# A change to a kernel

A Trainium2 kernel in raw Bass. Each change is traced through the code before it is run; then its result is given, and at the end why.

## The inputs

From the reference program:

~~~python
kernel_name = 'mk_conv_seq_d1_conv_nchw512_d5b107'
_drawn_inputs = setup_inputs
def setup_inputs(seed: int = 0):
    np.random.seed(seed)
    _w = jnp.asarray
    def _rec_inputs():
        import jax
        import jax.numpy as jnp
        _gk = jax.random.key(seed)
        x = 7.22e-05 + 1 * jax.random.normal(jax.random.fold_in(_gk, 1), (16, 512, 32, 32), jnp.float32)
        return x
    x = _rec_inputs()
    def _L0_conv_setup():
        import jax, jax.numpy as jnp
        import numpy as np
        NUM_HEADS = 8
        NUM_GROUPS = 32
        EPS = 1e-05
        def group_norm(x, scale, bias):
            b, c, t = x.shape
            xg = x.reshape(b, NUM_GROUPS, c // NUM_GROUPS, t)
            mean = xg.mean(axis=(2, 3), keepdims=True)
            var = xg.var(axis=(2, 3), keepdims=True)
            xn = ((xg - mean) * jax.lax.rsqrt(var + EPS)).reshape(b, c, t)
            return xn * scale[None, :, None] + bias[None, :, None]
        key = jax.random.key(seed)
        ks = jax.random.split(key, 3)
        b, c, h, w = (16, 512, 32, 32)
        x = jax.random.normal(ks[0], (b, c, h, w), dtype=jnp.float32)
        gn_scale = jnp.ones((c,), jnp.float32)
        gn_bias = jnp.zeros((c,), jnp.float32)
        w_qkv = jax.random.normal(ks[1], (3 * c, c), jnp.float32) * c ** (-0.5)
        b_qkv = jnp.zeros((3 * c,), jnp.float32)
        w_proj = jax.random.normal(ks[2], (c, c), jnp.float32) * c ** (-0.5)
        b_proj = jnp.zeros((c,), jnp.float32)
        return {'x': x, 'gn_scale': gn_scale, 'gn_bias': gn_bias, 'w_qkv': w_qkv, 'b_qkv': b_qkv, 'w_proj': w_proj, 'b_proj': b_proj}
    _L0_conv_all = _L0_conv_setup()
    _L0_conv_in = {k: v for k, v in _L0_conv_all.items() if k in ('gn_scale', 'gn_bias', 'w_qkv', 'b_qkv', 'w_proj', 'b_proj', )}
    del _L0_conv_all
    return {
        "x": x,
        "L0_conv_gn_scale": _L0_conv_in["gn_scale"],
        "L0_conv_gn_bias": _L0_conv_in["gn_bias"],
        "L0_conv_w_qkv": _L0_conv_in["w_qkv"],
        "L0_conv_b_qkv": _L0_conv_in["b_qkv"],
        "L0_conv_w_proj": _L0_conv_in["w_proj"],
        "L0_conv_b_proj": _L0_conv_in["b_proj"],
    }
def setup_inputs(seed=0):
    import zlib
    import numpy as np
    out = dict(_drawn_inputs(seed))
    spreads = {'L0_conv_gn_scale': (1.0, 0.545),
     'L0_conv_gn_bias': (0.0, 0.1),
     'L0_conv_b_qkv': (0.0, 0.1),
     'L0_conv_b_proj': (0.0, 0.1)}
    factors = {}
    for name, (base, spread) in spreads.items():
        noise = np.random.default_rng([zlib.crc32(name.encode()), seed]).standard_normal(out[name].shape)
        drawn = base * np.exp(spread * noise) if base else spread * noise
        out[name] = jnp.asarray(drawn.astype(out[name].dtype))
    for name, factor in factors.items():
        out[name] = (out[name] * factor).astype(out[name].dtype)
    return out
~~~

## The kernel

This version passes the check below. Parts that the changes do not touch are left out, as marked.

~~~python
from contextlib import ExitStack
import concourse.bass as bass
from concourse import mybir
F32 = mybir.dt.float32
F32R = mybir.dt.float32r
F16 = mybir.dt.float16
ALU = mybir.AluOpType
ACT = mybir.ActivationFunctionType
AX = mybir.AxisListType
B, C, T = 16, 512, 1024
HEADS, DH = 8, 64
GROUPS, EPS = 32, 1e-5
P = 128
KT = C // P
PAIRS = HEADS // 2
ITERS = B * PAIRS
NS = T // P
HALF = 512
QK_SCALE = float(DH) ** -0.25
XN_MAX = 128.0
V_RANGE = 32768.0
P_SHIFT = 4 * 0.6931471805599453
VW = 2 * DH + 2
OT_BANK = 3
PL_ON_DVE = (5,)
MAX_EARLY = [(tt, 0) for tt in range(NS // 2)]
MAX_ORDER = MAX_EARLY + [(tt, u) for tt in range(NS) for u in (0, 1) if (tt, u) not in MAX_EARLY]
def slots_of(i_static, x, tail, prep, xprep):
    y = 1 - x
    row_maxima = iter([("max", y, tt, u) for tt, u in MAX_ORDER] if prep else [])
    def maxima(n):
        return [u for _, u in zip(range(n), row_maxima)]
    if x == 0:
# ... lines 34 to 42 left out
        ]
    else:
        slots = [
            [("qk", y, 0)] * prep + [("proj", 4)] * tail,
            [("qk", y, 1)] * prep + [("proj", 5)] * tail,
            [("proj", 6)] * tail + maxima(2),
            maxima(2) + [("v", 0)] * prep + maxima(1),
            maxima(2) + [("v", 1)] * prep + maxima(1),
            maxima(4) + [("vt", 0)] * prep,
            maxima(4) + [("proj", 7)] * tail,
            [("m", y)] * prep,
        ]
    return slots
class Part:
    def __init__(self, base, first, last, tail, prep, xprep, steps=(0, 1)):
        self.base, self.first, self.last = base, first, last
        self.tail, self.prep, self.xprep, self.steps = tail, prep, xprep, steps
# ... lines 60 to 71 left out
    def number(self, i, u, x):
        return self.base + (i - self.first) * self.per + self.index[u, x]
    def start(self, i):
        return self.base + (i - self.first) * self.per
    def bank(self, u, x):
        return (self.base + self.index[u, x]) % 3
def parts_after(base):
    parts = []
    def add(first, last, **k):
        parts.append(Part(parts[-1].end if parts else base, first, last, **k))
    add(-1, -1, tail=False, prep=True, xprep=False, steps=(1,))
    add(0, 0, tail=False, prep=True, xprep=True)
    add(1, ITERS - PAIRS - 1, tail=True, prep=True, xprep=True)
    for i in range(ITERS - PAIRS, ITERS - 1):
        add(i, i, tail=True, prep=True, xprep=False)
    add(ITERS - 1, ITERS - 1, tail=True, prep=False, xprep=False)
    return parts
def attention_block(nc, x_in, gn_scale, gn_bias, w_qkv, b_qkv, w_proj, b_proj,
                    ident_in, group_in, mask_in, out, w_dram):
    ctx = ExitStack()
    def sb(name, shape, dt=F32):
        return ctx.enter_context(nc.sbuf_tensor(name, shape, dt))
    def sem(name):
        return ctx.enter_context(nc.semaphore(name))
    with ctx:
# ... lines 97 to 99 left out
        xs = sb("xs", [P, T])
        xn_h = sb("xn_h", [P, 2 * KT * T], F32R)
        xn_l = sb("xn_l", [P, 2 * KT * T], F32R)
# ... lines 103 to 109 left out
        v_f = sb("v_f", [P, T])
# ... lines 111 to 122 left out
        acc = sb("acc", [P, KT * T])
# ... lines 124 to 128 left out
        b_cols = sb("b_cols", [P, 16])
        dots = sb("dots", [P, 16])
        bn = sb("bn", [P, 12])
        mv = sb("mv", [P, 2])
        g_mean = sb("g_mean", [P, 1])
# ... lines 134 to 136 left out
        rstd = sb("rstd", [P, 1])
# ... lines 138 to 140 left out
        logits = ctx.enter_context(nc.psum_tensor("logits", [P, T], F32))
        o_ps = ctx.enter_context(nc.psum_tensor("o_ps", [P, 3 * HALF], F32))
        fill = [ctx.enter_context(nc.psum_tensor(f"fill{k}", [P, HALF], F32)) for k in range(3)]
        const_loaded = sem("const_loaded")
# ... lines 145 to 156 left out
        xs_in = sem("xs_in")
        acc_in = sem("acc_in")
# ... lines 159 to 179 left out
        y_done = sem("y_done")
        xn_hi = sem("xn_hi")
        xn_lo = sem("xn_lo")
# ... lines 183 to 186 left out
        waste = p_f[:, 6 * HALF:7 * HALF]
        wt_f = p_f[:, 7 * HALF:8 * HALF]
        st_h = [at_h[:, k * HALF:(k + 1) * HALF] for k in range(2)]
        st_l = [at_l[:, k * HALF:(k + 1) * HALF] for k in range(2)]
        NQK, NV, NP = HEADS, PAIRS, KT
        NW = NQK + NV + NP
        def w_rows(n):
            if n < NQK:
                r = n * 3 * DH
                return [(w_qkv[r:r + P, :], b_qkv[r:r + P], 0, P)]
            if n < NQK + NV:
                return [(w_qkv[r:r + DH, :], b_qkv[r:r + DH], x * DH, DH)
                        for x in range(2) for r in [(2 * (n - NQK) + x) * 3 * DH + 2 * DH]]
            r = (n - NQK - NV) * P
            return [(w_proj[r:r + P, :], b_proj[r:r + P], 0, P)]
        def w_loads(n):
            return len(w_rows(n))
        set_up = []
        for n in range(NW):
            set_up.append(("wt", n))
            if n >= NQK + NV:
                set_up.append(("pb", n - NQK - NV))
        first_x = len(set_up)
        for j in range(KT):
            set_up += [("mean", j), ("var", j)]
        number_of = {u: n for n, u in enumerate(set_up)}
        parts = parts_after(len(set_up))
        epilogue = parts[-1].end
        def for_parts(eng, body):
            for part in parts:
                if part.first == part.last:
                    body(part, part.first)
                else:
                    with eng.Fori(part.first, part.last + 1) as i:
                        body(part, i)
        def wait(eng, s, value):
            if isinstance(value, int) and value <= 0:
                return
            eng.wait_ge(s, value)
        def o_tile(tt, a, b):
            at = (tt // OT_BANK) * HALF + (tt % OT_BANK) * VW
            return o_ps[:, at + a:at + b]
        def o_tiles(a, b):
            return o_ps[:, :].rearrange("p (g w) -> p g w", g=3)[:, :, 0:OT_BANK * VW] \
                .rearrange("p g (t w) -> p g t w", t=OT_BANK)[:, :, :, a:b]
        def nine(t):
            return t[:, :].rearrange("p (g t d) -> p g t d", g=3, t=OT_BANK)
        def v_cols(x, a, b):
            return v_t[x][:, :].rearrange("p (s w) -> p s w", s=NS)[:, :, a:b]
        def xn_at(t, batch, j, a, n):
            return t[:, bass.ds((batch % 2) * (KT * T) + j * T + a, n)]
        def wait_low(eng, n, s):
            k, s4 = (n, s - 4) if s >= 4 else (n - 1, s + 4)
            on_dve = s4 in PL_ON_DVE
            same = [t for t in range(NS) if (t in PL_ON_DVE) == on_dve]
            count = k * len(same) + same.index(s4) + 1
            wait(eng, pl_dve if on_dve else pl_pool, count)
        def wait_low_of(eng, n, s):
            on_dve = s in PL_ON_DVE
            same = [t for t in range(NS) if (t in PL_ON_DVE) == on_dve]
            eng.wait_ge(pl_dve if on_dve else pl_pool, n * len(same) + same.index(s) + 1)
        def wait_apart(eng, s, value):
            if isinstance(value, int):
                return wait(eng, s, value)
            value = eng.to_reg(value)
            eng.wait_ge(const_set, 6 + CONST_DVE)
            eng.wait_ge(s, value)
        block = ctx.enter_context(nc.Block())
        @block.sync
        def _(eng):
            eng.dma_start(ident[:, :], ident_in).then_inc(const_loaded, 16)
            eng.dma_start(group_mean[:, :], group_in).then_inc(const_loaded, 16)
            eng.dma_start(own_tile[:, :], mask_in).then_inc(const_loaded, 16)
            eng.dma_start(gamma, gn_scale.rearrange("(a n) -> a n", a=1).to_broadcast([P, C])).then_inc(const_loaded, 16)
            eng.dma_start(beta, gn_bias.rearrange("(a n) -> a n", a=1).to_broadcast([P, C])).then_inc(const_loaded, 16)
            for n in range(NW):
                for _, bias, p0, k in w_rows(n):
                    eng.dma_start(b_cols[p0:p0 + k, n:n + 1], bias.rearrange("(p a) -> p a", a=1))\
                        .then_inc(const_loaded, 16)
            for n in range(NW):
                if n >= 2:
                    eng.wait_ge(fill_ready, number_of["wt", n - 2] + 1)
                for src, _, p0, k in w_rows(n):
                    eng.dma_start(raw[n % 2][p0:p0 + k, :], src).then_inc(w_loaded[n % 2], 16)
                if n == 3:
                    for o in range(KT):
                        eng.dma_start(acc[:, o * T:(o + 1) * T], x_in[0, o * P:(o + 1) * P, :])\
                            .then_inc(acc_in, 16)
                    eng.dma_start(xs[:, :], x_in[0, 0:P, :]).then_inc(xs_in, 16)
            for j in range(1, KT):
                eng.wait_ge(xn_lo, j)
                eng.dma_start(xs[:, :], x_in[0, j * P:(j + 1) * P, :]).then_inc(xs_in, 16)
            for k in range(2):
                eng.wait_ge(w_stored[k], 16 * NW)
            eng.dma_start(w_qk[0][:, :].bitcast(F32), w_dram[0, :, 0, :]).then_inc(wqk_in[0], 16)
            eng.dma_start(w_v[:, :].bitcast(F32), w_dram[0, :, 2, :]).then_inc(wv_in, 16)
            def loads(part, i, closes=False, more_x=True):
                if i_max(part) < ITERS - 1:
                    wait(eng, qk_hi, 4 * (2 * i + 1) + 4)
                    eng.dma_start(w_qk[1][:, :].bitcast(F32), w_dram[(i + 1) % PAIRS, :, 1, :]).then_inc(wqk_in[1], 16)
                if more_x:
                    wait(eng, xn_lo, KT + i + 1)
                    k = i + 1
                    eng.dma_start(xs[:, :], x_in[k // PAIRS + 1, bass.ds((k % PAIRS) * P, P), :])\
                        .then_inc(xs_in, 16)
                if i_max(part) < ITERS - 2:
                    wait(eng, qk_hi, 4 * (2 * i + 2) + 4)
                    eng.dma_start(w_qk[0][:, :].bitcast(F32), w_dram[(i + 2) % PAIRS, :, 0, :]).then_inc(wqk_in[0], 16)
                    wait(eng, vt_hi, 2 * (i + 1) + 1)
                    eng.dma_start(w_v[:, :].bitcast(F32), w_dram[(i + 2) % PAIRS, :, 2, :]).then_inc(wv_in, 16)
                if part.first >= 0:
                    if part.tail:
                        wait(eng, fill_ready, part.number(i, ("proj", 2 * KT - 1), 1) + 1)
                    eng.dma_start(w_p[:, :].bitcast(F32), w_dram[i % PAIRS, :, 3, :]).then_inc(wp_in, 16)
                if closes:
                    finish_batch(part, i)
            def i_max(part):
                return part.last
            def finish_batch(part, i):
# ... lines 306 to 311 left out
                for o in range(KT):
                    eng.wait_ge(acc_out, 16 * KT * b)
                    eng.dma_start(acc[:, o * T:(o + 1) * T], x_in[b, o * P:(o + 1) * P, :])\
                        .then_inc(acc_in, 16)
            main = parts[2]
            for part in parts:
# ... lines 318 to 334 left out
        def _(eng):
            eng.memset(minus_half[:, :], -0.5).then_inc(const_set, 1)
            eng.memset(p_shift[:, :], P_SHIFT).then_inc(const_set, 1)
            eng.memset(one_row[:, :], 1.0).then_inc(const_set, 1)
            for x in range(2):
                eng.memset(v_t[x][:, :], 1.0).then_inc(const_set, 1)
            eng.memset(p_bias[:, :], 0.0).then_inc(const_set, 1)
            def inverse_std(n, number):
                eng.wait_ge(fill_free, number + 1)
                wait(eng, y_done, n)
                eng.tensor_tensor(rstd[:, :], var_eps[:, :], minus_half[:, :], ALU.pow)\
                    .then_inc(rstd_done, 1)
            def norm_tile(n, batch, j):
                eng.wait_ge(xn_hi, n + 1)
                eng.tensor_tensor(xn_at(xn_l, batch, j, 0, T), xs[:, :],
                                  xn_at(xn_h, batch, j, 0, T).bitcast(F32), ALU.subtract)\
                    .then_inc(xn_lo, 1)
            eng.wait_ge(const_set, 6 + CONST_DVE)
            for j in range(KT):
                inverse_std(j, number_of["var", j])
                norm_tile(j, 0, j)
            def low_parts(i, x, s):
                g = (2 * i + x) * NS + s
                eng.wait_ge(ph_done, g + 1)
                wait(eng, pv_done, g - 3)
                r = (s % 4) * T
                eng.tensor_tensor(p_l[:, r:r + T], p_f[:, r:r + T], p_h[:, r:r + T], ALU.subtract)\
                    .then_inc(pl_pool, 1)
            def body(part, i):
                if part.first < 0:
                    return
                for x in range(2):
                    for s in range(NS):
                        if x == 0 and s == 1 and part.xprep:
                            inverse_std(i + KT, part.number(i, ("var",), 0))
                        if s not in PL_ON_DVE:
                            low_parts(i, x, s)
                        if x == 0 and s == 4 and part.xprep:
                            norm_tile(i + KT, i // PAIRS + 1, i % PAIRS)
            for_parts(eng, body)
        @block.scalar
        def _(eng):
            eng.wait_ge(const_set, 6 + CONST_DVE)
            for n in range(NW):
                u = number_of["wt", n]
# ... lines 380 to 383 left out
                if n < NQK:
                    eng.activation(st_h[n % 2], ps[:, :], ACT.Copy, scale=QK_SCALE).then_inc(wt_hi, 1)
                elif n < NQK + NV:
                    eng.activation(st_h[n % 2], ps[:, :], ACT.Copy).then_inc(wt_hi, 1)
                else:
                    o = n - NQK - NV
                    if o == 0:
                        eng.wait_ge(w_steps, W_STEPS)
                    if o >= 1:
                        eng.wait_ge(fill_ready, number_of["pb", o - 1] + 1)
                    eng.activation(wt_f, ps[:, :], ACT.Copy).then_inc(wt_raw, 1)
                    for k in range(KT):
                        a = eng.activation(st_h[n % 2][:, k * P:(k + 1) * P], ps[:, k * P:(k + 1) * P],
# ... lines 397 to 400 left out
                for part, st in enumerate((st_h, st_l)):
# ... lines 402 to 406 left out
                        src = st[n % 2].bitcast(F32)
                    else:
                        c = part * C + (n - NQK - NV) * P
                        dst = w_dram[:, :, 3, c:c + P].rearrange("k p c -> p k c")
                        src = st[n % 2].bitcast(F32).rearrange("p (k c) -> p k c", k=KT)
                    eng.dma_start(dst, src).then_inc(w_stored[n % 2], 16)
            def norm_tile(n, batch, j):
                wait_apart(eng, y_done, n + 1)
                eng.activation(xn_at(xn_h, batch, j, 0, T), xs[:, :], ACT.Copy).then_inc(xn_hi, 1)
            for j in range(KT):
                norm_tile(j, 0, j)
            def body(part, i):
                att = part.first >= 0
                for x in part.steps:
                    y = 1 - x
                    n = 2 * i + x
                    def high_parts(n, s):
                        g, r = n * NS + s, (s % 4) * T
                        eng.wait_ge(exp_done, g + 1)
                        wait(eng, pv_done, g - 3)
                        eng.activation(p_h[:, r:r + T], p_f[:, r:r + T], ACT.Copy).then_inc(ph_done, 1)
                    def second_k(half):
                        c = half * HALF
                        eng.wait_ge(qk_hi, 4 * (n + 1) + 2 * half + 2)
                        eng.activation(a_k[y][0:DH, c:c + HALF], a_k[y][DH:P, c:c + HALF].bitcast(F32),
                                       ACT.Copy).then_inc(k_copied, 1)
                    def of_unit(u):
                        ps = fill[part.bank(u, x)]
                        if u[0] in ("qk", "vt", "ot"):
                            wait_apart(eng, fill_ready, part.number(i, u, x) + 1)
                        if u[0] == "qk":
                            h, c = u[1], u[2] * HALF
                            head = (n + 1) % HEADS
                            for dst, to in ((a_q[h], 0), (a_k[h], DH)):
                                eng.activation(dst[to:to + DH, c:c + HALF], ps[to:to + DH, :],
                                               ACT.Identity,
                                               bias=qk_bias[to:to + DH, bass.ds(head, 1)])\
                                    .then_inc(qk_hi, 1)
                        elif u[0] == "vt":
                            eng.activation(v_cols(u[1], 0, DH),
                                           ps[:, :].rearrange("p (s d) -> p s d", s=NS), ACT.Copy)\
                                .then_inc(vt_hi, 1)
                        elif u[0] == "ot":
                            c = u[1] * HALF
                            eng.activation(at_h[:, c:c + HALF], ps[:, :], ACT.Copy).then_inc(at_hi, 1)
                    for s in range(NS):
                        units = part.slots[x][s]
# ... lines 454 to 479 left out
                            eng.dma_start(b_q[y][0:DH, :].bitcast(F32), a_q[y][0:DH, :].bitcast(F32))\
                                .then_inc(dup_q[y], 16)
                        if s == 0 and ("qk", y, 0) in units:
                            of_unit(("qk", y, 0))
                            second_k(0)
                        if x == 0 and s == 3 and part.xprep:
                            norm_tile(i + KT, i // PAIRS + 1, i % PAIRS)
            for_parts(eng, body)
            last = 2 * ITERS
            eng.wait_ge(pv_done, last * NS)
            eng.wait_ge(o_sum_done, last - 1)
            eng.wait_ge(r_done, last)
            eng.activation(nine(o_low), o_tiles(DH + 1, 2 * DH + 1), ACT.Copy).then_inc(o_low_done, 1)
            for h in range(2):
                u = epilogue + h
# ... lines 495 to 498 left out
        def _(eng):
            eng.memset(o_ps[:, :], 1.0).then_inc(const_set, 1)
            eng.wait_ge(const_set, 6 + 1)
            for x in range(2):
                for u in range(2):
                    eng.tensor_copy(b_k[x][DH:DH + NS, u * HALF:(u + 1) * HALF], one_row[DH:DH + NS, :])\
                        .then_inc(const_set, 1)
            eng.wait_ge(const_loaded, 16 * (5 + NW + NV))
            count = 0
            def step(a):
                nonlocal count
                count += 1
                a.then_inc(w_steps, 1)
                eng.wait_ge(w_steps, count)
            seen = [0, 0]
            for n in range(NW):
                w = raw[n % 2]
                seen[n % 2] += 16 * w_loads(n)
                eng.wait_ge(w_loaded[n % 2], seen[n % 2])
                if n < NQK + NV:
                    if n >= 2:
                        eng.wait_ge(fill_ready, number_of["wt", n - 2] + 1)
                    step(eng.tensor_tensor_reduce(out=waste, in0=w, in1=beta, scale=1.0, scalar=0.0,
                                                  op0=ALU.mult, op1=ALU.add, accum_out=dots[:, n:n + 1]))
# ... lines 523 to 556 left out
                    a.then_inc(fill_free, 1)
                    o = n - NQK - NV
                    u = number_of["pb", o]
                    eng.wait_ge(fill_ready, u + 1)
                    eng.tensor_scalar(p_bias[:, o:o + 1], fill[u % 3][:, 0:1], b_cols[:, n:n + 1],
                                      None, ALU.add).then_inc(fill_free, 1)
            def stats(n):
                eng.wait_ge(xs_in, 16 * (n + 1))
                for h in range(2):
                    a = eng.bn_stats(bn[:, 6 * h:6 * h + 6], xs[:, h * HALF:(h + 1) * HALF])
                a.then_inc(bn_done, 1)
                wait_apart(eng, bn_done, 2 * n + 1)
                eng.bn_aggr(mv[:, :], bn[:, :]).then_inc(bn_done, 1)
            def mean_unit(n, number, bank):
                eng.wait_ge(fill_ready, number + 1)
                eng.tensor_copy(g_mean[:, :], fill[bank][:, 0:1]).then_inc(fill_free, 1)
                eng.wait_ge(fill_free, number + 1)
                eng.tensor_tensor(dev[:, :], mv[:, 0:1], g_mean[:, :], ALU.subtract).then_inc(x_steps, 1)
                eng.wait_ge(x_steps, 3 * n + 1)
                eng.tensor_tensor(var_in[:, :], dev[:, :], dev[:, :], ALU.mult).then_inc(x_steps, 1)
                eng.wait_ge(x_steps, 3 * n + 2)
                eng.tensor_tensor(var_in[:, :], var_in[:, :], mv[:, 1:2], ALU.add).then_inc(x_steps, 1)
            def var_unit(n, number, bank):
                eng.wait_ge(fill_ready, number + 1)
                eng.tensor_scalar(var_eps[:, :], fill[bank][:, 0:1], EPS, None, ALU.add)\
                    .then_inc(fill_free, 1)
            def normalise(n):
                eng.wait_ge(rstd_done, n + 1)
                eng.tensor_scalar(xs[:, :], xs[:, :], g_mean[:, 0:1], rstd[:, 0:1],
                                  ALU.subtract, ALU.mult).then_inc(y_done, 1)
            for j in range(KT):
                stats(j)
                mean_unit(j, number_of["mean", j], number_of["mean", j] % 3)
                var_unit(j, number_of["var", j], number_of["var", j] % 3)
                normalise(j)
            def low_parts(n, s):
                g = n * NS + s
                eng.wait_ge(ph_done, g + 1)
                wait(eng, pv_done, g - 3)
                r = (s % 4) * T
                eng.tensor_tensor(p_l[:, r:r + T], p_f[:, r:r + T], p_h[:, r:r + T], ALU.subtract)\
                    .then_inc(pl_dve, 1)
            def row_sums(n):
                eng.wait_ge(pv_done, (n + 1) * NS)
                wait(eng, o_n_done, n)
                eng.reciprocal(r_sum[:, :].rearrange("p (g t a) -> p g t a", g=3, a=1),
                               o_tiles(DH, DH + 1)).then_inc(r_done, 1)
            def output(n):
                eng.wait_ge(o_low_done, n + 1)
                eng.tensor_tensor(nine(o_sum), o_tiles(0, DH), nine(o_low), ALU.add)\
                    .then_inc(o_sum_done, 1)
            def normed(n, x):
                eng.wait_ge(o_sum_done, n + 1)
                eng.wait_ge(r_done, n + 1)
                dst = o_n[:, :].rearrange("p (t c) -> p t c", t=NS)[:, :, x * DH:(x + 1) * DH]
                src = o_sum[:, 0:NS * DH].rearrange("p (t d) -> p t d", t=NS)
                rs = r_sum[:, 0:NS].rearrange("p (t a) -> p t a", a=1).to_broadcast([P, NS, DH])
                eng.tensor_tensor(dst, src, rs, ALU.mult).then_inc(o_n_done, 1)
            def attention_sum(u, number, bank, part, i, b):
                o, h = u[1] // 2, u[1] % 2
                eng.wait_ge(fill_ready, number + 1)
                if u[1] == 0:
                    eng.wait_ge(acc_in, 16 * KT * (b + 1))
                c = o * T + h * HALF
                p = (i - 1) % PAIRS
                eng.scalar_tensor_tensor(acc[:, c:c + HALF], fill[bank][:, :],
                                         p_bias[:, bass.ds(p * KT + o, 1)], acc[:, c:c + HALF],
                                         ALU.add, ALU.add).then_inc(fill_free, 1)
            def unit(part, i, x, u):
                n = 2 * i + x
                number, bank = part.number(i, u, x), part.bank(u, x)
                ps = fill[bank]
                if u[0] == "qk":
                    h, half = u[1], u[2]
                    c = half * HALF
                    head = (n + 1) % HEADS
                    eng.wait_ge(qk_hi, 4 * (n + 1) + 2 * half + 1)
                    eng.scalar_tensor_tensor(a_q[h][DH:P, c:c + HALF], ps[0:DH, :],
                                             qk_bias[0:DH, bass.ds(head, 1)],
                                             a_q[h][0:DH, c:c + HALF].bitcast(F32), ALU.add, ALU.subtract)\
                        .then_inc(q_lo, 1)
                    eng.wait_ge(qk_hi, 4 * (n + 1) + 2 * half + 2)
                    eng.scalar_tensor_tensor(b_k[h][0:DH, c:c + HALF], ps[DH:P, :],
                                             qk_bias[DH:P, bass.ds(head, 1)],
                                             a_k[h][DH:P, c:c + HALF].bitcast(F32), ALU.add, ALU.subtract)\
                        .then_inc(fill_free, 1)
                elif u[0] == "max":
                    _, h, tt, half = u
                    eng.wait_ge(fill_ready, number + 1)
                    if (tt, half) == MAX_ORDER[0]:
                        wait(eng, neg_done, n + 1)
                    eng.tensor_reduce(row_max[:, 2 * tt + half:2 * tt + half + 1], ps[:, :], AX.X, ALU.max)\
                        .then_inc(fill_free, 1)
                    if (tt, half) == MAX_ORDER[-1]:
                        eng.wait_ge(fill_free, number + 1)
                        eng.tensor_reduce(neg_max[:, :], row_max[:, :].rearrange("p (t h) -> p t h", h=2),
                                          AX.X, ALU.max, negate=True).then_inc(neg_done, 1)
                elif u[0] == "m":
                    h = u[1]
                    eng.wait_ge(fill_ready, number + 1)
                    src = ps[0:NS, 0:P].rearrange("j (a c) -> j a c", a=1).to_broadcast([NS, NS, P])
                    eng.tensor_tensor(b_q[h][DH:DH + NS, :].rearrange("j (a c) -> j a c", a=NS), src,
                                      own_tile[:, :].rearrange("j (a c) -> j a c", a=NS), ALU.mult)\
                        .then_inc(fill_free, 1)
                elif u[0] == "v":
                    eng.wait_ge(fill_ready, number + 1)
                    eng.tensor_copy(v_f[:, u[1] * HALF:(u[1] + 1) * HALF], ps[:, :]).then_inc(fill_free, 1)
                elif u[0] == "vt":
                    h = u[1]
                    eng.wait_ge(vt_hi, n + 2 if x == 0 else n + 2)
                    eng.tensor_tensor(v_cols(h, DH + 1, 2 * DH + 1),
                                      ps[:, :].rearrange("p (s d) -> p s d", s=NS),
                                      v_cols(h, 0, DH), ALU.subtract).then_inc(fill_free, 1)
                elif u[0] == "ot":
                    c = u[1] * HALF
                    eng.wait_ge(at_hi, 2 * (i - 1) + u[1] + 1)
                    eng.tensor_tensor(at_l[:, c:c + HALF], ps[:, :], at_h[:, c:c + HALF].bitcast(F32),
                                      ALU.subtract).then_inc(fill_free, 1)
                elif u[0] == "proj":
                    attention_sum(u, number, bank, part, i, (i - 1) // PAIRS)
                elif u[0] == "mean":
                    mean_unit(i + KT, number, bank)
                elif u[0] == "var":
                    var_unit(i + KT, number, bank)
            def body(part, i):
                att = part.first >= 0
                for x in part.steps:
                    n = 2 * i + x
                    for s in range(NS):
                        prev = NS - 1 if s == 0 else s - 1
                        first_step = part.first == 0 and x == 0
                        if x == 0 and s == 0 and part.xprep:
                            stats(i + KT)
                        units = part.slots[x][s]
                        if units[:1] == [("m", 1 - x)]:
                            unit(part, i, x, units[0])
                            units = units[1:]
                        if att and prev in PL_ON_DVE and not (s == 0 and first_step):
                            low_parts(n - 1 if s == 0 else n, prev)
                        if s == 1 and ("qk", 1 - x, 1) in units:
                            unit(part, i, x, units[0])
                            units = units[1:]
                        if units[:1] == [("var",)]:
                            unit(part, i, x, units[0])
                            units = units[1:]
                        if s == 1 and att and not first_step:
                            row_sums(n - 1)
                            if units:
                                unit(part, i, x, units[0])
                                units = units[1:]
                            output(n - 1)
                        for u in units:
                            unit(part, i, x, u)
                        if s == 1 and att and not first_step:
                            normed(n - 1, 1 - x)
                        if x == 0 and s == 2 and part.xprep:
                            normalise(i + KT)
            for_parts(eng, body)
            last = 2 * ITERS
            if NS - 1 in PL_ON_DVE:
                low_parts(last - 1, NS - 1)
            row_sums(last - 1)
            output(last - 1)
# ... lines 720 to 727 left out
                u = epilogue + 2 + k
                attention_sum(("proj", k), u, u % 3, None, ITERS, B - 1)
        @block.tensor
        def _(eng):
            def bank_free(number):
                wait(eng, fill_free, number - 2)
            eng.wait_ge(const_loaded, 16 * (5 + NW + NV))
            eng.wait_ge(const_set, 6 + CONST_DVE)
            for n in range(NW):
                u = number_of["wt", n]
                bank_free(u)
                if n < NQK + NV:
                    eng.wait_ge(w_scaled, n + 1)
# ... lines 741 to 758 left out
            def mean_unit(n, number, bank):
                bank_free(number)
                eng.wait_ge(bn_done, 2 * n + 2)
                eng.matmul(fill[bank][:, 0:1], group_mean[:, :], mv[:, 0:1], start=True, stop=True)\
                    .then_inc(fill_ready, 1)
            def var_unit(n, number, bank):
                bank_free(number)
                eng.wait_ge(x_steps, 3 * n + 3)
                eng.matmul(fill[bank][:, 0:1], group_mean[:, :], var_in[:, :], start=True, stop=True)\
                    .then_inc(fill_ready, 1)
# ... lines 769 to 771 left out
            def project(ps, w, batch, half, third):
                products = [(k, wp, xp) for k in range(KT) for wp, xp in ((0, xn_h), (0, xn_l), (1, xn_h))]
                n = len(products)
                for m in range(third * n // 3, (third + 1) * n // 3):
                    k, wp, xp = products[m]
                    c = wp * C + k * P
                    a = eng.matmul(ps[:, :], w[:, c:c + P], xn_at(xp, batch, k, half * HALF, HALF),
                                   start=m == 0, stop=m == n - 1)
                return a
            def out_product(u, bank):
                o, h = u[1] // 2, u[1] % 2
                c = h * HALF
                for m, (wp, ap) in enumerate(((0, at_h), (0, at_l), (1, at_h))):
                    a = eng.matmul(fill[bank][:, :], w_p[:, wp * C + o * P:wp * C + (o + 1) * P],
                                   ap[:, c:c + HALF], start=m == 0, stop=m == 2)
                a.then_inc(fill_ready, 1)
            def turn_output(u, bank):
                for k in range(4):
                    tt = 4 * u[1] + k
                    a = eng.transpose(fill[bank][:, k * P:(k + 1) * P], o_n[:, tt * P:(tt + 1) * P],
                                      ident[:, :])
                a.then_inc(fill_ready, 1)
            def unit(part, i, x, u):
                number, bank = part.number(i, u, x), part.bank(u, x)
                n = 2 * i + x
                ps = fill[bank]
                if u[0] == "mean":
                    return mean_unit(i + KT, number, bank)
                if u[0] == "var":
                    return var_unit(i + KT, number, bank)
                after = {("vt", 0): ("v", 1), ("proj", 0): ("ot", 1)}.get(u)
                due = part.index[u, x] - 2
                if after is not None:
                    due = max(due, part.index[after, x] + 1)
                (wait_apart if u[0] == "vt" else wait)(eng, fill_free, part.start(i) + due)
                if u[0] == "vt":
                    h = u[1]
                    r = h * DH
                    for s in range(NS):
                        a = eng.transpose(ps[:, s * DH:(s + 1) * DH], v_f[r:r + DH, s * P:(s + 1) * P],
                                          ident[r:r + DH, r:r + DH])
                    a.then_inc(fill_ready, 1)
                elif u[0] == "max":
                    _, y, tt, half = u
                    if (tt, half) == MAX_ORDER[0]:
                        eng.wait_ge(q_lo, 2 * (n + 1) + 1)
                        eng.wait_ge(k_copied, 2 * (n + 1) + 1)
                    if (tt, half) == MAX_ORDER[len(MAX_EARLY)]:
                        eng.wait_ge(q_lo, 2 * (n + 1) + 2)
                        eng.wait_ge(k_copied, 2 * (n + 1) + 2)
                    eng.matmul(ps[:, :], a_q[y][:, tt * P:(tt + 1) * P],
                               a_k[y][:, half * HALF:(half + 1) * HALF], start=True, stop=True)\
                        .then_inc(fill_ready, 1)
                elif u[0] == "m":
                    eng.wait_ge(neg_done, n + 2)
                    eng.transpose(ps[0:NS, 0:P], neg_max[:, :], ident[:, :]).then_inc(fill_ready, 1)
                elif u[0] == "ot":
                    if u[1] == 0:
                        eng.wait_ge(o_n_done, 2 * i)
                    turn_output(u, bank)
                elif u[0] == "proj":
                    if u[1] == 0:
                        eng.wait_ge(wp_in, 16 * i)
                    out_product(u, bank)
            def pieces_of(units):
                out = [(u, None) for u in units]
                for k, u in enumerate(units):
                    if u[0] in ("qk", "v"):
                        out[k] = (u, 2)
                        out.insert(max(0, k - 1), (u, 1))
                        out.insert(max(0, k - 2), (u, 0))
                        break
                return out
            def piece(part, i, x, u, third):
                if third is None:
                    unit(part, i, x, u)
                    return
                ps = fill[part.bank(u, x)]
                if u[0] == "qk":
                    w, pair, half, loaded = w_qk[u[1]], i + x, u[2], wqk_in[u[1]]
                else:
                    w, pair, half, loaded = w_v, i + 1, u[1], wv_in
                if third == 0:
                    wait(eng, fill_free, part.start(i) + part.index[u, x] - 2)
                    if half == 0:
                        eng.wait_ge(loaded, 16 * (pair + 1))
                        if u[:2] == ("qk", 0):
                            eng.wait_ge(xn_lo, KT * (pair // PAIRS) + KT)
                a = project(ps, w, pair // PAIRS, half, third)
                if third == 2:
                    a.then_inc(fill_ready, 1)
# ... lines 863 to 879 left out
            def values(n, x, s, first, end):
                g = n * NS + s
                if first == 0:
                    if s == 0:
                        wait(eng, o_sum_done, n)
                    wait_low_of(eng, n, s)
                r = (s % 4) * T
                v = v_t[x]
                for tt in range(first, end):
                    c = r + tt * P
                    eng.matmul(o_tile(tt, 0, DH + 1), p_l[:, c:c + P], v[:, s * VW:s * VW + DH + 1],
                               start=s == 0 and tt % OT_BANK == 0, stop=False, skip_group_check=True)
                    a = eng.matmul(o_tile(tt, 0, 2 * DH + 1), p_h[:, c:c + P], v[:, s * VW:s * VW + 2 * DH + 1],
                                   start=False, stop=s == NS - 1, skip_group_check=True)
                if end == NS:
                    a.then_inc(pv_done, 1)
            def body(part, i):
                att = part.first >= 0
                for x in part.steps:
                    n = 2 * i + x
                    for s in range(NS):
                        units = pieces_of(part.slots[x][s])
                        if not att:
                            for u in units:
                                piece(part, i, x, *u)
                            continue
                        pn, px, ps = (n, x, s - 2) if s >= 2 else (n - 1, 1 - x, NS - 2 + s)
                        has_values = not (part.first == 0 and x == 0 and s < 2)
                        done = 0 if has_values else NS
                        if s == 0 and has_values:
                            values(pn, px, ps, 0, NS)
                            done = NS
                        if s == 1:
                            for u in [u for u in units if u[0][0] in ("qk", "var")]:
                                piece(part, i, x, *u)
                            units = [u for u in units if u[0][0] not in ("qk", "var")]
                        scores(part, i, x, s)
                        if s == 1 and has_values:
                            values(pn, px, ps, 0, NS)
                            done = NS
                        for k, u in enumerate(units):
                            piece(part, i, x, *u)
                            upto = (k + 1) * NS // len(units)
                            if upto > done and not (s == 2 and k == 0):
                                values(pn, px, ps, done, upto)
                                done = upto
                        if done < NS:
                            values(pn, px, ps, done, NS)
# ... lines 928 to 941 left out
CONST_DVE = 1 + 4
_LOADS = [1] * HEADS + [2] * PAIRS + [1] * KT
W_SEEN = [16 * sum(_LOADS[m] for m in range(n % 2, n + 1, 2)) for n in range(len(_LOADS))]
W_STEPS = 2 * HEADS + 6 * PAIRS - 0
def kernel(x, L0_conv_gn_scale, L0_conv_gn_bias, L0_conv_w_qkv, L0_conv_b_qkv, L0_conv_w_proj,
# ... lines 947 to 968 left out
    args = [nc.dram_tensor(k, a.shape, F32, kind="ExternalInput").ap() for k, a in arrays.items()]
    out = nc.dram_tensor("out", (B, C, T), F32, kind="ExternalOutput").ap()
    w_dram = nc.dram_tensor("w_dram", (PAIRS, P, 4, 2 * C), F32, kind="Internal").ap()
# ... lines 972 to 975 left out
~~~

## The check

Each version is built for the chip and then run in the instruction-level simulator with its race detector on. The run must end, and the outputs must be finite and agree with the reference within bounds. A version can fail by a data race, a semaphore race, a deadlock, NaN or inf, wrong values, a read of memory that it has not written, or a refusal by the build. The simulator fills memory that was never written with NaN and refuses most reads of bytes that still belong to an earlier tile.

## Change 1, to the kernel above

~~~diff
--- before.py
+++ after.py
@@ -46,10 +46,10 @@
             [("qk", y, 0)] * prep + [("proj", 4)] * tail,
             [("qk", y, 1)] * prep + [("proj", 5)] * tail,
             [("proj", 6)] * tail + maxima(2),
-            maxima(2) + [("v", 0)] * prep + maxima(1),
-            maxima(2) + [("v", 1)] * prep + maxima(1),
-            maxima(4) + [("vt", 0)] * prep,
-            maxima(4) + [("proj", 7)] * tail,
+            maxima(2) + [("v", 0)] * prep + maxima(2),
+            maxima(2) + [("v", 1)] * prep + maxima(2),
+            maxima(2) + [("vt", 0)] * prep + maxima(1),
+            maxima(3) + [("proj", 7)] * tail,
             [("m", y)] * prep,
         ]
     return slots
@@ -190,23 +190,21 @@
         st_l = [at_l[:, k * HALF:(k + 1) * HALF] for k in range(2)]
         NQK, NV, NP = HEADS, PAIRS, KT
         NW = NQK + NV + NP
+        CONST_LOADS = 5 + 4
         def w_rows(n):
             if n < NQK:
                 r = n * 3 * DH
-                return [(w_qkv[r:r + P, :], b_qkv[r:r + P], 0, P)]
+                return [(w_qkv[r:r + P, :], 0, P)]
             if n < NQK + NV:
-                return [(w_qkv[r:r + DH, :], b_qkv[r:r + DH], x * DH, DH)
+                return [(w_qkv[r:r + DH, :], x * DH, DH)
                         for x in range(2) for r in [(2 * (n - NQK) + x) * 3 * DH + 2 * DH]]
             r = (n - NQK - NV) * P
-            return [(w_proj[r:r + P, :], b_proj[r:r + P], 0, P)]
-        def w_loads(n):
-            return len(w_rows(n))
+            return [(w_proj[r:r + P, :], 0, P)]
         set_up = []
         for n in range(NW):
             set_up.append(("wt", n))
             if n >= NQK + NV:
                 set_up.append(("pb", n - NQK - NV))
-        first_x = len(set_up)
         for j in range(KT):
             set_up += [("mean", j), ("var", j)]
         number_of = {u: n for n, u in enumerate(set_up)}
@@ -235,6 +233,8 @@
             return v_t[x][:, :].rearrange("p (s w) -> p s w", s=NS)[:, :, a:b]
         def xn_at(t, batch, j, a, n):
             return t[:, bass.ds((batch % 2) * (KT * T) + j * T + a, n)]
+        def first_y(j):
+            return (xs, v_f)[j % 2]
         def wait_low(eng, n, s):
             k, s4 = (n, s - 4) if s >= 4 else (n - 1, s + 4)
             on_dve = s4 in PL_ON_DVE
@@ -259,23 +259,23 @@
             eng.dma_start(own_tile[:, :], mask_in).then_inc(const_loaded, 16)
             eng.dma_start(gamma, gn_scale.rearrange("(a n) -> a n", a=1).to_broadcast([P, C])).then_inc(const_loaded, 16)
             eng.dma_start(beta, gn_bias.rearrange("(a n) -> a n", a=1).to_broadcast([P, C])).then_inc(const_loaded, 16)
-            for n in range(NW):
-                for _, bias, p0, k in w_rows(n):
-                    eng.dma_start(b_cols[p0:p0 + k, n:n + 1], bias.rearrange("(p a) -> p a", a=1))\
-                        .then_inc(const_loaded, 16)
+            of_head = b_qkv.rearrange("(n r) -> r n", n=HEADS)
+            of_pair = b_qkv.rearrange("(n x r) -> x r n", n=PAIRS, x=2)
+            eng.dma_start(b_cols[:, 0:NQK], of_head[0:P, :]).then_inc(const_loaded, 16)
+            for x in range(2):
+                eng.dma_start(b_cols[x * DH:(x + 1) * DH, NQK:NQK + NV], of_pair[x, 2 * DH:3 * DH, :])\
+                    .then_inc(const_loaded, 16)
+            eng.dma_start(b_cols[:, NQK + NV:NW], b_proj.rearrange("(n r) -> r n", n=NP))\
+                .then_inc(const_loaded, 16)
             for n in range(NW):
                 if n >= 2:
                     eng.wait_ge(fill_ready, number_of["wt", n - 2] + 1)
-                for src, _, p0, k in w_rows(n):
+                for src, p0, k in w_rows(n):
                     eng.dma_start(raw[n % 2][p0:p0 + k, :], src).then_inc(w_loaded[n % 2], 16)
                 if n == 3:
                     for o in range(KT):
                         eng.dma_start(acc[:, o * T:(o + 1) * T], x_in[0, o * P:(o + 1) * P, :])\
                             .then_inc(acc_in, 16)
-                    eng.dma_start(xs[:, :], x_in[0, 0:P, :]).then_inc(xs_in, 16)
-            for j in range(1, KT):
-                eng.wait_ge(xn_lo, j)
-                eng.dma_start(xs[:, :], x_in[0, j * P:(j + 1) * P, :]).then_inc(xs_in, 16)
             for k in range(2):
                 eng.wait_ge(w_stored[k], 16 * NW)
             eng.dma_start(w_qk[0][:, :].bitcast(F32), w_dram[0, :, 0, :]).then_inc(wqk_in[0], 16)
@@ -344,15 +344,15 @@
                 wait(eng, y_done, n)
                 eng.tensor_tensor(rstd[:, :], var_eps[:, :], minus_half[:, :], ALU.pow)\
                     .then_inc(rstd_done, 1)
-            def norm_tile(n, batch, j):
+            def norm_tile(n, batch, j, y):
                 eng.wait_ge(xn_hi, n + 1)
-                eng.tensor_tensor(xn_at(xn_l, batch, j, 0, T), xs[:, :],
+                eng.tensor_tensor(xn_at(xn_l, batch, j, 0, T), y[:, :],
                                   xn_at(xn_h, batch, j, 0, T).bitcast(F32), ALU.subtract)\
                     .then_inc(xn_lo, 1)
             eng.wait_ge(const_set, 6 + CONST_DVE)
             for j in range(KT):
                 inverse_std(j, number_of["var", j])
-                norm_tile(j, 0, j)
+                norm_tile(j, 0, j, first_y(j))
             def low_parts(i, x, s):
                 g = (2 * i + x) * NS + s
                 eng.wait_ge(ph_done, g + 1)
@@ -370,7 +370,7 @@
                         if s not in PL_ON_DVE:
                             low_parts(i, x, s)
                         if x == 0 and s == 4 and part.xprep:
-                            norm_tile(i + KT, i // PAIRS + 1, i % PAIRS)
+                            norm_tile(i + KT, i // PAIRS + 1, i % PAIRS, xs)
             for_parts(eng, body)
         @block.scalar
         def _(eng):
@@ -410,11 +410,11 @@
                         dst = w_dram[:, :, 3, c:c + P].rearrange("k p c -> p k c")
                         src = st[n % 2].bitcast(F32).rearrange("p (k c) -> p k c", k=KT)
                     eng.dma_start(dst, src).then_inc(w_stored[n % 2], 16)
-            def norm_tile(n, batch, j):
+            def norm_tile(n, batch, j, y):
                 wait_apart(eng, y_done, n + 1)
-                eng.activation(xn_at(xn_h, batch, j, 0, T), xs[:, :], ACT.Copy).then_inc(xn_hi, 1)
+                eng.activation(xn_at(xn_h, batch, j, 0, T), y[:, :], ACT.Copy).then_inc(xn_hi, 1)
             for j in range(KT):
-                norm_tile(j, 0, j)
+                norm_tile(j, 0, j, first_y(j))
             def body(part, i):
                 att = part.first >= 0
                 for x in part.steps:
@@ -483,7 +483,7 @@
                             of_unit(("qk", y, 0))
                             second_k(0)
                         if x == 0 and s == 3 and part.xprep:
-                            norm_tile(i + KT, i // PAIRS + 1, i % PAIRS)
+                            norm_tile(i + KT, i // PAIRS + 1, i % PAIRS, xs)
             for_parts(eng, body)
             last = 2 * ITERS
             eng.wait_ge(pv_done, last * NS)
@@ -503,7 +503,7 @@
                 for u in range(2):
                     eng.tensor_copy(b_k[x][DH:DH + NS, u * HALF:(u + 1) * HALF], one_row[DH:DH + NS, :])\
                         .then_inc(const_set, 1)
-            eng.wait_ge(const_loaded, 16 * (5 + NW + NV))
+            eng.wait_ge(const_loaded, 16 * CONST_LOADS)
             count = 0
             def step(a):
                 nonlocal count
@@ -513,7 +513,7 @@
             seen = [0, 0]
             for n in range(NW):
                 w = raw[n % 2]
-                seen[n % 2] += 16 * w_loads(n)
+                seen[n % 2] += 16 * len(w_rows(n))
                 eng.wait_ge(w_loaded[n % 2], seen[n % 2])
                 if n < NQK + NV:
                     if n >= 2:
@@ -560,10 +560,9 @@
                     eng.wait_ge(fill_ready, u + 1)
                     eng.tensor_scalar(p_bias[:, o:o + 1], fill[u % 3][:, 0:1], b_cols[:, n:n + 1],
                                       None, ALU.add).then_inc(fill_free, 1)
-            def stats(n):
-                eng.wait_ge(xs_in, 16 * (n + 1))
+            def stats(n, x):
                 for h in range(2):
-                    a = eng.bn_stats(bn[:, 6 * h:6 * h + 6], xs[:, h * HALF:(h + 1) * HALF])
+                    a = eng.bn_stats(bn[:, 6 * h:6 * h + 6], x[:, h * HALF:(h + 1) * HALF])
                 a.then_inc(bn_done, 1)
                 wait_apart(eng, bn_done, 2 * n + 1)
                 eng.bn_aggr(mv[:, :], bn[:, :]).then_inc(bn_done, 1)
@@ -580,15 +579,21 @@
                 eng.wait_ge(fill_ready, number + 1)
                 eng.tensor_scalar(var_eps[:, :], fill[bank][:, 0:1], EPS, None, ALU.add)\
                     .then_inc(fill_free, 1)
-            def normalise(n):
+            def normalise(n, y, x):
                 eng.wait_ge(rstd_done, n + 1)
-                eng.tensor_scalar(xs[:, :], xs[:, :], g_mean[:, 0:1], rstd[:, 0:1],
+                eng.tensor_scalar(y[:, :], x, g_mean[:, 0:1], rstd[:, 0:1],
                                   ALU.subtract, ALU.mult).then_inc(y_done, 1)
+            eng.wait_ge(acc_in, 16 * KT)
+            x0 = [acc[:, j * T:(j + 1) * T] for j in range(KT)]
+            stats(0, x0[0])
             for j in range(KT):
-                stats(j)
                 mean_unit(j, number_of["mean", j], number_of["mean", j] % 3)
                 var_unit(j, number_of["var", j], number_of["var", j] % 3)
-                normalise(j)
+                if j + 1 < KT:
+                    stats(j + 1, x0[j + 1])
+                if j >= 2:
+                    eng.wait_ge(xn_lo, j - 1)
+                normalise(j, first_y(j), x0[j])
             def low_parts(n, s):
                 g = n * NS + s
                 eng.wait_ge(ph_done, g + 1)
@@ -686,10 +691,12 @@
                         prev = NS - 1 if s == 0 else s - 1
                         first_step = part.first == 0 and x == 0
                         if x == 0 and s == 0 and part.xprep:
-                            stats(i + KT)
+                            eng.wait_ge(xs_in, 16 * (i + 1))
+                            stats(i + KT, xs)
                         units = part.slots[x][s]
-                        if units[:1] == [("m", 1 - x)]:
-                            unit(part, i, x, units[0])
+                        if s == 6:
+                            for u in units[:1]:
+                                unit(part, i, x, u)
                             units = units[1:]
                         if att and prev in PL_ON_DVE and not (s == 0 and first_step):
                             low_parts(n - 1 if s == 0 else n, prev)
@@ -710,7 +717,7 @@
                         if s == 1 and att and not first_step:
                             normed(n - 1, 1 - x)
                         if x == 0 and s == 2 and part.xprep:
-                            normalise(i + KT)
+                            normalise(i + KT, xs, xs[:, :])
             for_parts(eng, body)
             last = 2 * ITERS
             if NS - 1 in PL_ON_DVE:
@@ -731,7 +738,7 @@
         def _(eng):
             def bank_free(number):
                 wait(eng, fill_free, number - 2)
-            eng.wait_ge(const_loaded, 16 * (5 + NW + NV))
+            eng.wait_ge(const_loaded, 16 * CONST_LOADS)
             eng.wait_ge(const_set, 6 + CONST_DVE)
             for n in range(NW):
                 u = number_of["wt", n]
@@ -917,6 +924,9 @@
                         if s == 1 and has_values:
                             values(pn, px, ps, 0, NS)
                             done = NS
+                        if s == NS - 1:
+                            done = 5
+                            values(pn, px, ps, 0, done)
                         for k, u in enumerate(units):
                             piece(part, i, x, *u)
                             upto = (k + 1) * NS // len(units)
~~~

### Trace

1. The diff, hunk by hunk.
 - `slots_of`, x == 1: row maxima are redistributed over slots 3 to 6 (`fill` banks).
 - `w_rows` loses the bias; `w_loads` and `first_x` go; `CONST_LOADS = 9` is new.
 - `first_y(j)` alternates `xs` and `v_f`.
 - Sync: the bias loads become four DMAs into `b_cols`; the four set-up loads of `xs` go.
 - Pool and ACT `norm_tile` take the source `y`.
 - DVE: `stats` and `normalise` take operands, set-up reads `acc`, and `xs_in` is counted from 16*(i+1).
 - DVE, s == 6: the first unit runs before `low_parts`.
 - PE, s == 7: `values(..., 0, 5)` runs before the units.

2. Maxima count. Before: 2+3+3+4+4 = 16. After: 2+4+4+3+3 = 16, and `MAX_ORDER` has 16 entries. The unit count per step stays, so bank rotation modulo 3 is not upset by a changed total. The fifth maximum, `MAX_ORDER[4]`, still comes after `v 0` in slot 3 and still waits for `q_lo` and `k_copied` of the second half.

3. Slot 3 on PE: units [a, b, v, c, d]. `pieces_of` gives v0, a, v1, b, v2, c, d. v holds index k, its first third waits for `fill_free` start+k-2, so the unit three earlier is released; a and b use the other two banks. c has index k+1 and waits for a's predecessors and a to be freed, not for v. No cycle.

4. Slot 5: [max, max, vt, max]. Is `vt` behind `v 1`? Two maxima of slot 4 and two of slot 5 lie between, so `vt` is at v1+5; index-2 = v1+3 exceeds the required v1+1. The maximum after it, vt+1, needs only units through vt-2. In slot 6 the second maximum (vt+3) needs `vt` freed, which needs `vt_hi` from ACT. PE has issued `scores` of slot 6 by then. ACT's loop middle is left out, but `vt` stays in slot 5, and before the change a slot 6 maximum needed it too.

5. DVE at s == 6: can the first unit block `low_parts(n, 5)` for ever? The unit's `fill_ready` comes from PE in slot 6. PE there has passed `values` for s = 3 (a Pool part), and the unit precedes `values` for s = 4 (Pool again). The DVE part for s = 5 is first demanded by PE in slot 7. So the unit does not depend on the part that it precedes. In the final part the unit is `("proj", 7)`, with the same order. An `m` formerly treated early in slot 7 has prev = 6, which is not in `PL_ON_DVE`, so losing the special case there alters nothing. The x == 0 slots are left out.

6. PE at s == 7: ps = 5, so `values(pn, px, 5, 0, 5)` waits for `pl_dve`; DVE issues that part in slot 6, before slot 7's units. With one unit, `upto` = 8 and tiles 5 to 7 follow with first = 5, no second wait. With no unit, `done < NS` gives the same. Two units give 4 (skipped), then 8. Each tile is written once, and `pv_done` rises only at end == 8. `start` is only for s == 0, so no accumulation bits are cleared.

7. Bias loads. `of_head` has r = 192: column n, partition p is b_qkv[192n+p], as before. `of_pair[x, 128:192]` gives b_qkv[(2n+x)*192+128+r], again the former element. b_proj gives 128n+r. Columns 0:8, 8:12 and 12:16 fill the 16 used. DMAs: 5+1+2+1 = 9 = `CONST_LOADS`; both DVE and PE wait for 144. The source's last dim is strided; the Trainium skill says such a DMA lowers to a descriptor per element. The largest is 1024 descriptors over 16 engines, 64 each, far below 65,535. A builder check on this is not visible.

8. `acc` as source. Four DMAs at n == 3 raise `acc_in` to 64; DVE waits `16 * KT` = 64, the whole amount. Later loads of `acc` wait for `acc_out`, so they cannot meet this wait. `attention_sum` writes `acc` on DVE much later, behind further waits.

9. `xs_in`. With the set-up loads gone, the first load is k = 0 (i = -1), after `xn_lo` >= 4. At i = 0 DVE waits for 16, at i = 1 for 32; load k = 1 waits `xn_lo` >= 5. Tile 2's readers of `xs`, ACT through `xn_hi` and Pool through `xn_lo`, are finished before load 0. Nothing overtakes.

10. `xs` and `v_f` as a pair. normalise(0) writes `xs`, 1 writes `v_f`, 2 writes `xs` after `xn_lo` >= 1, 3 writes `v_f` after `xn_lo` >= 2. Pool's subtraction waits for `xn_hi`, so ACT's read is covered too. Who overwrites `v_f` next? The `v` unit of the opening part, after `fill_ready`; PE passed `xn_lo` >= 4 at `("qk", 0, 0)` earlier. Closed.

11. Set-up pipelining on DVE. stats(j+1) overwrites `bn` and `mv` after var_unit(j), whose `fill_ready` implies `x_steps` 3j+3 and the earlier matmul on `mv`. `var_eps` is rewritten in var_unit(j+1), after normalise(j) waited `rstd_done` j+1. `rstd` is rewritten by Pool after `wait(eng, y_done, n)`. Closed.

12. `g_mean`: normalise(j) reads it as a pointer scalar, and mean_unit(j+1) now writes it with only `fill_ready` between, which depends on stats(j+1), issued before normalise(j). Formerly stats and its `bn_done` wait stood between. So no semaphore orders this write after that read. Both are on DVE, and the Trainium skill describes its queue as strict FIFO; its stale-data warning concerns a read after a write, not a write after a read. The scalar is needed from the first element, while the later copy writes at the end of its pipe. A detector that ignores program order on one engine would object; the printed code does not decide that.

13. Sync's earlier progress. Without the `xn_lo` waits it reaches `w_stored` sooner, 16*NW per parity: eight tiles times two stores times 16 = 256 = 16*16. The weight loads follow completed stores. Operands: the new DVE reads are fp32 SBUF slices of `acc`, legal, with `stats` slicing an AP of 1024 columns into halves.

14. Weighing. Counts, values and slot order agree. The riskiest new access is the `v_f` reuse, closed by `eng.wait_ge(xn_lo, j - 1)` and PE's `xn_lo` wait. What remains open is the same-engine overwrite of `g_mean` (possible race report) and the strided bias DMA. Neither follows to a certain failure, so a pass is the likelier forecast.

Verdict before the run: it passes the check (chance of passing: 69 in 100).

### Result

The version was refused by the build.

~~~text
ValueError: Your last dimension for in_b_qkv ap.ap=[[1, 128], [192, 8]] isn't contiguous! This results in O(n) DMAs for 1 element each. Fix or silence with `dma_start(..., allow_slow_non_contiguous=True)` or `with nc.allow_non_contiguous_dma(reason=...)`, which add [1, 1] padding
  line 982, in kernel: attention_block(nc, *args, out, w_dram)
  line 255, in attention_block: @block.sync
  line 264, in _: eng.dma_start(b_cols[:, 0:NQK], of_head[0:P, :]).then_inc(const_loaded, 16)
~~~

## Trying a fix

Step 7 found the strided source: `of_head[0:P, :]` is [[1, 128], [192, 8]], refused at line 264; both `of_pair` loads and the `b_proj` load share the slip. Column loads end in [1, 1] and make 5+8+8+4 = 25 increments. Step 13's `g_mean` overwrite gets a `y_done` wait too.

~~~diff
--- before.py
+++ after.py
@@ -191,5 +191,5 @@
         NQK, NV, NP = HEADS, PAIRS, KT
         NW = NQK + NV + NP
-        CONST_LOADS = 5 + 4
+        CONST_LOADS = 5 + NW + NV
         def w_rows(n):
             if n < NQK:
@@ -260,12 +260,16 @@
             eng.dma_start(gamma, gn_scale.rearrange("(a n) -> a n", a=1).to_broadcast([P, C])).then_inc(const_loaded, 16)
             eng.dma_start(beta, gn_bias.rearrange("(a n) -> a n", a=1).to_broadcast([P, C])).then_inc(const_loaded, 16)
-            of_head = b_qkv.rearrange("(n r) -> r n", n=HEADS)
-            of_pair = b_qkv.rearrange("(n x r) -> x r n", n=PAIRS, x=2)
-            eng.dma_start(b_cols[:, 0:NQK], of_head[0:P, :]).then_inc(const_loaded, 16)
-            for x in range(2):
-                eng.dma_start(b_cols[x * DH:(x + 1) * DH, NQK:NQK + NV], of_pair[x, 2 * DH:3 * DH, :])\
+            def bias_column(n, p0, k, bias):
+                eng.dma_start(b_cols[p0:p0 + k, n:n + 1], bias.rearrange("(p a) -> p a", a=1))\
                     .then_inc(const_loaded, 16)
-            eng.dma_start(b_cols[:, NQK + NV:NW], b_proj.rearrange("(n r) -> r n", n=NP))\
-                .then_inc(const_loaded, 16)
+            for n in range(NQK):
+                r = n * 3 * DH
+                bias_column(n, 0, P, b_qkv[r:r + P])
+            for n in range(NV):
+                for x in range(2):
+                    r = (2 * n + x) * 3 * DH + 2 * DH
+                    bias_column(NQK + n, x * DH, DH, b_qkv[r:r + DH])
+            for n in range(NP):
+                bias_column(NQK + NV + n, 0, P, b_proj[n * P:(n + 1) * P])
             for n in range(NW):
                 if n >= 2:
@@ -588,4 +592,5 @@
             stats(0, x0[0])
             for j in range(KT):
+                wait(eng, y_done, j)
                 mean_unit(j, number_of["mean", j], number_of["mean", j] % 3)
                 var_unit(j, number_of["var", j], number_of["var", j] % 3)
~~~

The column access pattern is the one that the passing kernel used, and the DVE and PE waits become 400, the whole sum of 25 loads. The added wait reaches `y_done` j only after normalise(j - 1), already issued, so it cannot block, and it orders the `g_mean` overwrite. A fault in the new slot orders or the reuse of `v_f` could still show, but the traced orders favour a pass. Chance of passing: 83 in 100.

The patched version passed the check.

The run confirms that column loads pass the build and that 25 loads match both waits; it was the simulator's check, not a run on a chip. The patch cures the fault for the check but gives up the merging into four loads. "Step 13's `g_mean` overwrite" is wrong: step 12 raised it. The `y_done` wait was not tested alone, so neither its need nor a race without it is proven.

## Why change 1 failed

The rule is the build's: in raw Bass it refuses a `dma_start` whose last dimension isn't contiguous, as one with a step above 1 and a count above 1, unless `allow_slow_non_contiguous=True` on the call or an enclosing `nc.allow_non_contiguous_dma(reason=...)` allows it. The order "r n" in the rearranged biases puts the long step last. The former loads took one column each through `bias.rearrange("(p a) -> p a", a=1)`, whose source is one run with a step of 1, and that protected them. The descriptor count in step 7 is far below the limit, but the build's rule does not depend on that limit.

On a chip. The build refuses this version, so no program exists and nothing reaches a chip.

The trace in hindsight. Step 7 went wrong. It saw that "The source's last dim is strided", gave the descriptor cost, and then set the matter aside with "A builder check on this is not visible"; step 14 left it open and forecast a pass. A refusal by the build got too little weight. The replaced line, `bias.rearrange("(p a) -> p a", a=1)`, read its source with a step of 1, and the new loads put the long step last with no flag; that difference was in the diff.

Step 12 left the `g_mean` overwrite open, which was fair. The `stats` and `bn_done` wait that it names did stand between and gave the former order, but it did not name the semaphore chain that gave it as well. In the passing kernel `stats` began with `eng.wait_ge(xs_in, 16 * (n + 1))`; in the set-up that load waited for `xn_lo`, which follows `xn_hi` and `y_done`, so the next write of `g_mean` came after `normalise`. The change removed that chain. The patched version restores the order with `wait(eng, y_done, j)` before `mean_unit`. Whether the detector would have objected without it is not run.

To carry over. When separate column loads are merged into one rearranged `dma_start`, write out the steps of the source: a last dimension with a step above 1 and a count above 1 isn't contiguous and is refused by this builder in raw Bass unless the call carries the flag that allows it or stands inside the context that does.
